# A change to a kernel

A Trainium2 kernel in raw Bass. Each change is traced through the code before it is run; then its result is given, and at the end why.

## The inputs

From the reference program:

~~~python
kernel_name = 'mk_gnn_preln_d1_gnn_r32_0dda8d'
_drawn_inputs = setup_inputs
def setup_inputs(seed: int=0):
    np.random.seed(seed)
    _w = jnp.asarray
    def _rec_inputs():
        import jax
        import jax.numpy as jnp
        _gk = jax.random.key(seed)
        x = -0.0001006 + 1 * jax.random.normal(jax.random.fold_in(_gk, 1), (3125, 96), jnp.float32)
        _s = jax.random.randint(jax.random.fold_in(_gk, 2), (50000,), 0, 3125, jnp.int32)
        _d = jax.random.randint(jax.random.fold_in(_gk, 3), (50000,), 0, 3125, jnp.int32)
        _loop = jnp.arange(3125, dtype=jnp.int32)
        src = jnp.concatenate([_s, _d, _loop])
        dst = jnp.concatenate([_d, _s, _loop])
        _o = jnp.argsort(dst, stable=True)
        src = src[_o]
        dst = dst[_o]
        edge_attr_17 = jax.random.uniform(jax.random.fold_in(_gk, 11), (103125, 17), jnp.float32, 0.0, 1)
        return (x, src, dst, edge_attr_17)
    x, src, dst, edge_attr_17 = _rec_inputs()
    def _L0_gnn_setup():
        import jax, jax.numpy as jnp
        import numpy as np
        N = 50000
        E = 25000
        D = 96
        ED = 17
        key = jax.random.key(seed)
        ks = jax.random.split(key, 12)
        x = jax.random.normal(ks[0], (N, D), dtype=jnp.float32)
        edge_index = jax.random.randint(ks[1], (2, E), 0, N, dtype=jnp.int64)
        edge_attr = jax.random.uniform(ks[2], (E, ED), dtype=jnp.float32)
        s = 1.0 / np.sqrt(ED)
        W1 = jax.random.uniform(ks[3], (D, ED), jnp.float32, -s, s)
        b1 = jax.random.uniform(ks[4], (D,), jnp.float32, -s, s)
        s = 1.0 / np.sqrt(D)
        W2 = jax.random.uniform(ks[5], (D, D), jnp.float32, -s, s)
        b2 = jax.random.uniform(ks[6], (D,), jnp.float32, -s, s)
        Ws = jax.random.uniform(ks[7], (D, D), jnp.float32, -s, s)
        bs = jax.random.uniform(ks[8], (D,), jnp.float32, -s, s)
        Wn = jax.random.uniform(ks[9], (D, D), jnp.float32, -s, s)
        bn = jax.random.uniform(ks[10], (D,), jnp.float32, -s, s)
        return {'x': x, 'edge_index': edge_index, 'edge_attr': edge_attr, 'W1': W1, 'b1': b1, 'W2': W2, 'b2': b2, 'Ws': Ws, 'bs': bs, 'Wn': Wn, 'bn': bn}
    _L0_gnn_all = _L0_gnn_setup()
    _L0_gnn_in = {k: v for k, v in _L0_gnn_all.items() if k in ('W1', 'b1', 'W2', 'b2', 'Ws', 'bs', 'Wn', 'bn')}
    del _L0_gnn_all
    return {'x': x, 'src': src, 'dst': dst, 'edge_attr_17': edge_attr_17, 'L0_gnn_W1': _L0_gnn_in['W1'], 'L0_gnn_b1': _L0_gnn_in['b1'], 'L0_gnn_W2': _L0_gnn_in['W2'], 'L0_gnn_b2': _L0_gnn_in['b2'], 'L0_gnn_Ws': _L0_gnn_in['Ws'], 'L0_gnn_bs': _L0_gnn_in['bs'], 'L0_gnn_Wn': _L0_gnn_in['Wn'], 'L0_gnn_bn': _L0_gnn_in['bn']}
def setup_inputs(seed=0):
    import zlib
    import numpy as np
    out = dict(_drawn_inputs(seed))
    spreads = {}
    factors = {}
    for name, (base, spread) in spreads.items():
        noise = np.random.default_rng([zlib.crc32(name.encode()), seed]).standard_normal(out[name].shape)
        drawn = base * np.exp(spread * noise) if base else spread * noise
        out[name] = jnp.asarray(drawn.astype(out[name].dtype))
    for name, factor in factors.items():
        out[name] = (out[name] * factor).astype(out[name].dtype)
    return out
~~~

## The kernel

This version passes the check below. Parts that the changes do not touch are left out, as marked.

~~~python
import concourse.bass as bass
from concourse import mybir
from contextlib import ExitStack
N, D, ED, E = 3125, 96, 17, 103125
P = 128
TILE = P
BLOCK = 4
HALF = 4
HTILES = BLOCK * HALF
UNIT = 2 * HALF
TILES = -(-E // TILE)
BLOCKS = -(-TILES // BLOCK)
UNITS = BLOCKS // UNIT
REST = BLOCKS - UNITS * UNIT
HALVES = -(-BLOCKS // HALF)
TPAD = HALVES * HTILES
PADS = TPAD * TILE - E
BPAD = HALVES * HALF
PEG = (3, 3)
BANKS = 2
RBUFS = 4
SLOTS = 2 * BLOCK
UPEG = sum(PEG)
PMAX = max(PEG)
WIN = 32
SWEEP = 512
SWEEPS = -(-N // SWEEP)
AGGW = SWEEPS * SWEEP
NP = 125
NC = N // NP
OWN_S, CHUNK_S, FINAL_S, STORE_S = 2, 4, 6, 7
LIMS = -(-(BLOCKS + UNIT) // UNIT)
CHUNKS = [(0, 9), (9, 17), (17, NC)]
SHARES = [(5, 4), (4, 4), (4, 4)]
assert [sum(n) for n in SHARES] == [c1 - c0 for c0, c1 in CHUNKS]
NPARTS = 3
RAW_BLOCKS = HALF
RAW = RAW_BLOCKS * BLOCK
A_PART = [0, 0, 0, 1, 1, 1, 2]
W_PART = [0, 1, 2, 0, 1, 2, 0]
KA = len(A_PART) * ED
KS = KA + NPARTS
KP = P
assert AGGW >= N + WIN and KS <= P and 0 < REST <= HALF and TILES - UNITS * UNIT * BLOCK <= HTILES - PMAX
PICKS = PMAX * TILE
PICK_ROW = TILE + 2
PICKS_LATE = 3
PAIR = 2
ROW_SLOTS = [(0, 16), (16, 28), (28, 36), (36, 48), (48, 56), (56, 72), (72, 80)]
ROW_TURNS = {4 + i: (80 + 4 * i, 84 + 4 * i) for i in range(PAIR * UNIT - 4)}
ROW_J = HTILES - PMAX - 1
ROW_TILES = [(2 * u + 1) * HTILES + ROW_J for u in range(3, UNITS, PAIR)]
ROW_GROUPS = len(ROW_TILES)
assert UNITS % PAIR == 1 and ROW_GROUPS == UNITS // PAIR - 1 and max(b for _, b in ROW_TURNS.values()) == TILE and HTILES - PMAX - ROW_J == 1
def peg_before(u, k):
    return UPEG * u + (0 if k else -PEG[0])
def peg_slices(k):
    work = [(j, c) for j in range(PEG[k]) for c in range(NC)]
    return [work[q * len(work) // HALF:(q + 1) * len(work) // HALF] for q in range(HALF)]
def peg_slot(k, q, slot):
    part = peg_slices(k)[q]
    return part[slot * len(part) // SLOTS:(slot + 1) * len(part) // SLOTS]
def picks_before(h, q):
    return HALF * (h - 1) + 1 + q
def peg_ends(k, q):
    return [j for j, c in peg_slices(k)[q] if c == NC - 1]
def peg_bank(k, j):
    return (j + k * PEG[0]) % BANKS
def peg_reuse(k, j):
    order = [peg_bank(a, b) for a in range(2) for b in range(PEG[a])] * 2
    at = UPEG + j + k * PEG[0]
    return next(d for d in range(1, at) if order[at - d] == order[at])
def gnn_layer(nc, x, src, src_rows, row_src, dst, attr, attr_rows, w1, w1_part, b1, w2, ws, wn, out):
    fp32, bf16, fp16, i32 = (mybir.dt.float32, mybir.dt.bfloat16, mybir.dt.float16, mybir.dt.int32)
    ALU = mybir.AluOpType
    ACT = mybir.ActivationFunctionType
    AX = mybir.AxisListType
    x_v = x.rearrange("(p c) f -> p c f", p=NP)
    x_rows = x.rearrange("(c p) f -> p c f", p=NP)
    h_dram = nc.dram_tensor("h_rows", [N, D], fp32, kind="Internal").ap()
    h_v = h_dram.rearrange("(p c) f -> p c f", p=NP)
    with ExitStack() as ctx:
        def sb(name, shape, dt=fp32):
            return ctx.enter_context(nc.sbuf_tensor(name, shape, dt))
        def sem(name):
            return ctx.enter_context(nc.semaphore(name))
        def bank(name, dt=fp32):
            return ctx.enter_context(nc.psum_tensor(name, [P, 2048 // mybir.dt.size(dt)], dt))
# ... lines 89 to 126 left out
        first = sb("first", [P, 1])
# ... lines 128 to 130 left out
        raw_stats = sb("raw_stats", [P, RAW, 6])
        raw_stat = sb("raw_stat", [P, 6, RAW])
        idx_sb = [sb(f"idx{k}", [P, HTILES], i32) for k in range(2)]
        srcb = [sb(f"srcb{k}", [NP, PICKS], i32) for k in range(2)]
        srcx = [sb(f"srcx{k}", [NP, PICKS], fp16) for k in range(2)]
        pick = [sb(f"pick{k}", [NP, NC, PMAX, PICK_ROW], bf16) for k in range(2)]
        nat = [sb(f"nat{k}", [P, HTILES, ED]) for k in range(2)]
        nat_r = sb("nat_r", [P, HTILES, ED])
        stack = [sb(f"stack{k}", [P, HTILES, KP], bf16) for k in range(2)]
# ... lines 140 to 142 left out
        g_sb = [sb(f"gathered{k}", [P, HTILES, D]) for k in range(2)]
# ... lines 144 to 154 left out
        ps_g = [bank(f"ps_g{k}") for k in range(BANKS)]
# ... lines 156 to 172 left out
        srcb_in = [sem(f"srcb_in{k}") for k in range(2)]
        nat_in = [sem(f"nat_in{k}") for k in range(2)]
        stackT_in = [sem(f"stackT_in{k}") for k in range(2)]
        srcx_done, pick_done, ahi_done, ar_done, amid_done, stack_done = (
            sem(n) for n in ("srcx_done", "pick_done", "ahi_done", "ar_done", "amid_done", "stack_done"))
        gathered = [sem(f"gathered_in{s}") for s in range(UNIT)]
# ... lines 179 to 182 left out
        peg_done, evac_done = sem("peg_done"), sem("evac_done")
# ... lines 184 to 187 left out
            sem("m_" + n) for n in ("nat", "idx", "gather", "t", "copy", "l1", "relu", "l2", "msg", "hot", "scat",
                                    "agg", "dst", "mask"))
        block = ctx.enter_context(nc.Block())
        def known(i):
            return isinstance(i, int)
        def wait_count(eng, s, count):
            if not (known(count) and count < 1):
                eng.wait_ge(s, count)
        def landed(u, s):
            if known(u) and u < 0:
                return 0
            k, q = s // HALF, s % HALF
            each = max(0, min(BLOCK, HTILES - PEG[k] - q * BLOCK))
            first = BLOCK if k == 0 else each
            if known(u) and u == UNITS:
                each_last = max(0, min(BLOCK, TILES - (UNITS * UNIT + s) * BLOCK))
                return 16 * (first + each * (UNITS - 1) + each_last)
            return 16 * first + 16 * each * u
        def unit_of(at):
            return PAIR * at[0] + 1 + at[1]
        def last_slot(eng, at):
            v, a = at
            if a == 0 and not (known(v) and v == 0):
                eng.wait_ge(row_copied, 16 * v)
            else:
                eng.wait_ge(gathered[UNIT - 1], 16 * v + 16 * (2 + a))
        def rows_free(eng, v):
            eng.wait_ge(row_idx_in, 16 * v + 16)
            eng.nop(nofuse=True)
            if known(v):
                eng.wait_ge(h_out, 32 * len(CHUNKS))
            else:
                eng.wait_ge(row_copied, 16 * v)
            eng.nop(nofuse=True)
        def row_numbers(engine, part):
            return nc.values_load_multi_w_load_instructions(
                row_idx[0:1, part[0]:part[1]], engines=[engine], min_val=0, max_val=N - 1,
                skip_runtime_bounds_check_because="node numbers of the edge list are below N")[1]
        def row_gathers(eng, part, rows):
            for p, r in zip(range(*part), rows):
                eng.dma_start(row_sb[p:p + 1, :], h_dram[bass.ds(r, 1), :]).then_inc(rows_in, 16)
        def next_block(u, s):
            return (u, s + 1) if s < UNIT - 1 else (u + 1, 0)
        def flag_on(eng):
            eng.wait_ge(flag_ready, 1)
            return eng.value_load(misfits[0:1, 0:1], min_val=0, max_val=TPAD * TILE)
        assert max(c for k in range(2) for j, c in peg_slices(k)[0]) < NC * (HALF - 1) // HALF
        NODE_TASKS = -(-NC // 4)
        NODE_EARLY = 5
        assert 2 < NODE_EARLY < NODE_TASKS <= NODE_EARLY + 2
# ... lines 238 to 243 left out
        def _(sp):
# ... lines 245 to 248 left out
            def load_attr(u, k):
                h = 2 * u + k
                wait_count(sp, ar_done, h - 1)
                sp.dma_start(nat[k][:, :, :], attr[h]).then_inc(nat_in[k], 16)
            def load_half(u, k, at=None, parts=(None, None), first=None):
                h = 2 * u + k
                wait_count(sp, srcx_done, h - 1)
                if not (known(u) and h == 0):
                    last_tiles = src_rows[bass.ds(h * HTILES + HTILES - PMAX, PMAX), :]
                    sp.dma_start(srcb[k][:, :], last_tiles.rearrange("t e -> (t e)").unsqueeze(0)
                                 .broadcast_to([NP, PICKS])).then_inc(srcb_in[k], 16)
                if not known(u) or u > 0:
                    load_attr(u + k, 1 - k)
                if parts[0] is not None:
                    row_gathers(sp, parts[0], row_numbers(mybir.EngineType.SP, parts[0]))
                for q in range(HALF):
                    if at is not None and HALF * k + q == UNIT - 1:
                        last_slot(sp, at)
                    else:
                        wait_count(sp, gathered[HALF * k + q], landed(u - 1, HALF * k + q))
                    sp.nop(nofuse=True)
                sp.dma_start(idx_sb[k][:, :], src[h]).then_inc(idx_in[k], 16)
# ... lines 271 to 274 left out
            def deliver(v, k, j):
                u = PAIR * v + 1
                sp.wait_ge(rows_in, 16 * TILE * v)
                sp.nop(nofuse=True)
                sp.wait_ge(msg_done, HALF * (2 * u + k - 1))
                sp.nop(nofuse=True)
                sp.dma_start(g_sb[k][:, j, :], row_sb[:, :]).then_inc(row_copied, 16)
            def transpose(u, k):
                h = 2 * u + k
                sp.wait_ge(stack_done, h + 1)
                sp.nop(nofuse=True)
                wait_count(sp, l1_done, HALF * (h - 1))
                sp.nop(nofuse=True)
                sp.dma_start_transpose(stackT[k][:, :, :], stack[k][:, :, :].rearrange("p t f -> p (t f)")
                                       ).then_inc(stackT_in[k], 16)
# ... lines 290 to 310 left out
            def pair(v):
                u = unit_of((v, 0))
                transpose(u, 1)
                if not (known(v) and v == 0):
                    deliver(v, 1, ROW_J)
                rows = not (known(v) and v == ROW_GROUPS)
                slots = ROW_SLOTS if rows else [None] * len(ROW_SLOTS)
                if rows:
                    sp.dma_start(row_idx[:, :], row_src[:, bass.ds(TILE * v, TILE)]).then_inc(row_idx_in, 16)
                load_half(u + 1, 0, (v, 0), (None, slots[0]), first=v if rows else None)
                transpose(u + 1, 0)
                load_half(u + 1, 1, (v, 0), slots[1:3])
                transpose(u + 1, 1)
                load_half(u + 2, 0, (v, 1), slots[3:5])
                transpose(u + 2, 0)
                load_half(u + 2, 1, (v, 1), slots[5:7])
# ... lines 327 to 338 left out
                def load_tile(t):
                    wait_count(sp, m_gather, 16 * t)
                    sp.dma_start(idx_one[:, :], src_rows[bass.ds(t, 1), :].rearrange("t p -> p t")
                                 ).then_inc(m_idx, 16)
                    wait_count(sp, m_t, t)
                    sp.dma_start(nat_one[:, :], attr_rows[bass.ds(t * TILE, TILE), :]).then_inc(m_nat, 16)
# ... lines 345 to 352 left out
        def _(pool):
            pool.memset(ones[:, :], 1.0).then_inc(ones_set, 1)
            pool.iota(diff[:, :], [[1, P]], base=0, channel_multiplier=-1).then_inc(iota_set, 1)
            pool.iota(first_i[:, :], [[1, 1]], base=0, channel_multiplier=NC).then_inc(iota_set, 1)
            pool.iota(iota_i[:, :], [[1, SWEEP]], base=0, channel_multiplier=0).then_inc(iota_set, 1)
            pool.iota(lim_i[:, :], [[NP, LIMS], [0, UNIT]], base=-NP, channel_multiplier=0).then_inc(iota_set, 1)
            def gather(u, k, tiles, rows=h_dram):
                pool.wait_ge(idx_in[k], 16 * u + 16)
                wait_count(pool, msg_done, HALF * (2 * u + k - 1))
                pool.nop(nofuse=True)
                for j in range(tiles):
                    pool.indirect_dma_start(
                        g_sb[k][:, j, :], None, rows[:, :],
                        bass.IndirectOffsetOnAxis(ap=idx_sb[k][:, j:j + 1], axis=0)
                    ).then_inc(gathered[HALF * k + j // BLOCK], 16)
            gather(0, 0, HTILES, rows=x)
            pool.wait_ge(h_out, 32 * len(CHUNKS))
            gather(0, 1, HTILES - PEG[1])
            with pool.Fori(1, 1 + PAIR) as u:
                gather(u, 0, HTILES - PEG[0])
                gather(u, 1, HTILES - PEG[1])
            with pool.Fori(1 + PAIR, UNITS, PAIR) as u:
                gather(u, 0, HTILES - PEG[0])
                gather(u, 1, HTILES - PEG[1] - 1)
                gather(u + 1, 0, HTILES - PEG[0])
                gather(u + 1, 1, HTILES - PEG[1])
            gather(UNITS, 0, TILES - UNITS * UNIT * BLOCK)
            with pool.If(flag_on(pool) > 0):
                pool.wait_ge(msg_done, BLOCKS)
                def gather_tile(t):
                    wait_count(pool, m_msg, t)
                    pool.wait_ge(m_idx, 16 * t + 16)
                    pool.nop(nofuse=True)
                    pool.indirect_dma_start(
                        g_sb[0][:, 0, :], None, h_dram[:, :],
                        bass.IndirectOffsetOnAxis(ap=idx_one[:, :], axis=0)).then_inc(m_gather, 16)
                gather_tile(0)
                with pool.Fori(1, TILES) as t:
# ... lines 391 to 394 left out
            def attr_hi(u, k):
                act.wait_ge(nat_in[k], 16 * u + 16)
                wait_count(act, stackT_in[k], 16 * u)
                a.copy(stack[k][:, :, 0:3 * ED].rearrange("p t (n f) -> p t n f", n=3),
                       nat[k][:, :, :].unsqueeze(2).broadcast_to([P, HTILES, 3, ED])).then_inc(ahi_done, 1)
            def attr_mid(u, k):
                act.wait_ge(ar_done, 2 * u + k + 1)
                a.copy(stack[k][:, :, 3 * ED:6 * ED].rearrange("p t (n f) -> p t n f", n=3),
                       nat_r[:, :, :].unsqueeze(2).broadcast_to([P, HTILES, 3, ED])).then_inc(amid_done, 1)
# ... lines 404 to 426 left out
            def relu(u, s):
                b = UNIT * u + s
                act.wait_ge(l1_done, b + 1)
                wait_count(act, l2_done, b + 1 - RBUFS)
                a.activation(r_sb[s % RBUFS][0:D, :], ps_l1[s % 2][0:D, :], ACT.Relu).then_inc(relu_done, 1)
            def own_copy(c):
                act.wait_ge(l2_done, UNIT * c + FINAL_S)
                a.copy(own_chunk[:, :], hT[:, bass.ds(c * NP, NP)]).then_inc(own_done, 1)
            def store(c):
                act.wait_ge(fin_done, c + 1)
                act.dma_start(out[bass.ds(c * NP, NP), :], fin_sb[:, :]).then_inc(row_io, 16)
            def node_evacuate(i):
                act.wait_ge(node_ps, i + 1)
                n = min(4, NC - 4 * i)
                a.copy(hT_v[:, :, 4 * i:4 * i + n],
                       ps_g[i % 2][0:D, 0:n * NP].rearrange("p (c n) -> p n c", c=n)).then_inc(node_sb, 1)
            def turn(u, s, last=False, part=None):
                k, q = s // HALF, s % HALF
                early = known(u) and u == 0 and s < HALF
                if part is not None:
                    rows = row_numbers(mybir.EngineType.Activation, part)
                if not (last and s == REST - 1):
                    relu(*next_block(u, s))
                if early and s + 1 < RAW_BLOCKS:
                    raw_normalize(s + 1)
                if q == 1 and not last:
                    attr_hi(u + 1, k)
                if q == 2 and not last:
                    attr_mid(u + 1, k)
                if s == OWN_S and not (known(u) and u == 0):
                    own_copy(u - 1)
                if s == STORE_S and not (known(u) and u == 0):
                    store(u - 1)
                if part is not None:
                    row_gathers(act, part, rows)
            def raw_normalize(q):
                for j in range(q * BLOCK, (q + 1) * BLOCK):
                    last = a.activation(g_sb[0][:, j, :], g_sb[0][:, j, :], ACT.Relu, bias=raw_stat[:, 0, j:j + 1],
                                        scale=raw_stat[:, 3, j:j + 1])
                last.then_inc(raw_done, 1)
# ... lines 467 to 484 left out
            def pair(v):
                u = unit_of((v, 0))
                for i in range(PAIR * UNIT):
                    rows = not (known(v) and v == ROW_GROUPS)
                    if rows and i == min(ROW_TURNS):
                        rows_free(act, v)
                    turn(u + i // UNIT, i % UNIT, part=ROW_TURNS.get(i) if rows else None)
# ... lines 492 to 501 left out
                def tile_step(t):
                    act.wait_ge(m_t, t + 1)
                    wait_count(act, m_l1, t)
                    a.copy(natT_one[:, :], one_t).then_inc(m_copy, 1)
                    act.wait_ge(m_l1, t + 1)
                    wait_count(act, m_l2, t)
                    a.activation(r_sb[0][0:D, 0:TILE], one_l1, ACT.Relu,
                                 bias=b1_sb[:, 0:1]).then_inc(m_relu, 1)
# ... lines 510 to 513 left out
        def _(pe):
# ... lines 515 to 520 left out
            def node_task(i):
                wait_count(pe, node_sb, i - 1)
                for c in range(min(4, NC - 4 * i)):
                    last = nc.tensor.transpose(ps_g[i % 2][0:D, c * NP:(c + 1) * NP], h_sb[:, 4 * i + c, :],
                                               ident[0:NP, 0:NP])
                last.then_inc(node_ps, 1)
# ... lines 527 to 533 left out
            def final(c):
                pe.wait_ge(own_done, c + 1)
                mm(ps_fin, own_chunk[:, :], ws_sb[:, :], start=True, stop=False)
                if known(c) and c == NC - 1:
                    pe.wait_ge(agg_done, BLOCKS)
                    mm(ps_fin, aggT[:, c * NP:(c + 1) * NP], wn_sb[:, :], start=False, stop=True).then_inc(fin_ps, 1)
                else:
                    pe.wait_ge(chunk_done, c + 1)
                    mm(ps_fin, agg_chunk[:, :], wn_sb[:, :], start=False, stop=True).then_inc(fin_ps, 1)
            def layer1(u, s):
                b = UNIT * u + s
                k, q = s // HALF, s % HALF
                if q == 0:
                    pe.wait_ge(stackT_in[k], 16 * u + 16)
                wait_count(pe, relu_done, b - 1)
                mm(ps_l1[s % 2][0:D, :], w1_s[:, :],
                   stackT[k][0:KS, q * BLOCK:(q + 1) * BLOCK, :].rearrange("k t e -> k (t e)"),
                   start=True, stop=True).then_inc(l1_done, 1)
            def layer2(u, s, j):
                b = UNIT * u + s
                if j == 0:
                    pe.wait_ge(relu_done, b + 1)
                    wait_count(pe, msg_done, b - 1)
                    if s == FINAL_S - 1 and not (known(u) and u == 0):
                        final(u - 1)
                    if known(u) and u == 1 and s == HALF:
                        pe.wait_ge(outside_ready, 1)
                        for i in range(2):
                            total = mm(ps_count, outside[:, i:i + 1], ones[:, 0:1], start=(i == 0), stop=(i == 1))
                        total.then_inc(count_ps, 1)
                last = mm(ps_l2[s % 2][:, j * D:(j + 1) * D], r_sb[s % RBUFS][:, j * TILE:(j + 1) * TILE],
                          w2_sb[:, :], start=True, stop=True)
                if j == BLOCK - 1:
                    last.then_inc(l2_done, 1)
            def scatter(u, s, j):
                b = UNIT * u + s
                if j == 0:
                    pe.wait_ge(msg_done, b + 1)
                    pe.wait_ge(hot_done, b + 1)
                    wait_count(pe, agg_done, b - 1)
                last = mm(ps_ag[s % 2][0:D, 0:WIN], msg[s % 2][:, j, :], hot[s % 2][:, j, :],
                          start=(j == 0), stop=(j == BLOCK - 1))
                if j == BLOCK - 1:
                    last.then_inc(scat_done, 1)
            def gather(u, s, slot):
                k, q = s // HALF, s % HALF
                if q == 0 and slot == 0:
                    pe.wait_ge(pick_done, picks_before(2 * u + k, HALF - 1))
                if q == 1 and slot == 0:
                    pe.wait_ge(pick_done, picks_before(2 * u + k, HALF))
                for j, c in peg_slot(k, q, slot):
                    ps = ps_g[peg_bank(k, j)]
                    if c == 0:
                        wait_count(pe, evac_done, peg_before(u, k) + j - peg_reuse(k, j) + 1)
                    at = PMAX - PEG[k] + j
                    last = mm(ps[:, 0:NPARTS * D], pick[k][:, c, at, 0:TILE],
                              h_part[:, c].rearrange("p n f -> p (n f)"), start=(c == 0), stop=(c == NC - 1))
                    if c == NC - 1:
                        last.then_inc(peg_done, 1)
            def turn(u, s, last=False):
                early = known(u) and u == 0 and s < HALF
                if not (last and s == REST - 1):
                    layer1(*next_block(u, s))
                for j in range(BLOCK):
                    if not (known(u) and UNIT * u + s < 1):
                        layer2(*((u, s - 1) if s >= 1 else (u - 1, s + UNIT - 1)), j)
                    if not (early or last):
                        gather(u, s, j)
                for j in range(BLOCK):
                    if not (known(u) and UNIT * u + s < 2):
                        scatter(*((u, s - 2) if s >= 2 else (u - 1, s + UNIT - 2)), j)
                    if not (early or last):
                        gather(u, s, BLOCK + j)
            for s in range(UNIT):
                if s == 0:
                    layer1(0, 0)
                if s == HALF:
                    pe.wait_ge(h_parts, 1)
                    pe.wait_ge(node_sb, NODE_TASKS)
                turn(0, s)
            for s in range(UNIT):
                turn(1, s)
            with pe.Fori(2, UNITS) as u:
                for s in range(UNIT):
                    turn(u, s)
            for s in range(REST):
                turn(UNITS, s, last=True)
            for j in range(BLOCK):
# ... lines 622 to 652 left out
        def _(dve):
            v = nc.vector
            steps = [0]
            def step(ins):
                steps[0] += 1
                ins.then_inc(v_step, 1)
                dve.wait_ge(v_step, steps[0])
            def attr_r(u, k):
                h = 2 * u + k
                dve.wait_ge(ahi_done, h + 1)
                wait_count(dve, amid_done, h)
                wait_count(dve, stack_done, h)
                v.tensor_tensor(nat_r[:, :, :], nat[k][:, :, :], stack[k][:, :, 0:ED],
                                ALU.subtract).then_inc(ar_done, 1)
            def attr_lo(u, k):
                h = 2 * u + k
                dve.wait_ge(amid_done, h + 1)
                v.tensor_tensor(stack[k][:, :, 6 * ED:7 * ED], nat_r[:, :, :], stack[k][:, :, 3 * ED:4 * ED],
                                ALU.subtract).then_inc(stack_done, 1)
# ... lines 672 to 714 left out
            dve.wait_ge(base_ps, 1)
            v.tensor_scalar(base_b[:, :], ps_l2[0][:, 0:BPAD], 0.0, None, ALU.max).then_inc(base_read, 1)
            dve.wait_ge(base_read, 1)
            step(v.tensor_copy(base_i[:, :], base_b[0:1, :]))
# ... lines 719 to 721 left out
            def src_offsets(u, k):
                h = 2 * u + k
                dve.wait_ge(srcb_in[k], 16 * (u + k))
                wait_count(dve, pick_done, picks_before(h - 1, 0))
                v.tensor_scalar(srcx[k][:, :], srcb[k][:, :], first[0:NP, 0:1], None,
                                ALU.subtract).then_inc(srcx_done, 1)
                dve.wait_ge(srcx_done, h + 1)
            def picks(u, k, q, part):
                h = 2 * u + k
                if q == 0 and part == 0:
                    wait_count(dve, peg_done, peg_before(u - 1, k) + PEG[k])
                cols = slice((PMAX - PEG[k]) * TILE, PICKS)
                c0, c1 = NC * q // HALF, NC * (q + 1) // HALF
                mid = c1 - PICKS_LATE
                for c in range(mid, c1) if part else range(c0, mid):
                    last = v.tensor_scalar(pick[k][:, c, PMAX - PEG[k]:PMAX, 0:TILE],
                                           srcx[k][:, cols].rearrange("p (j e) -> p j e", e=TILE), float(c), None,
                                           ALU.is_equal)
                if part:
                    last.then_inc(pick_done, 1)
            def message(u, s, pos=None):
                b, k, q = UNIT * u + s, s // HALF, s % HALF
                dve.wait_ge(l2_done, b + 1)
                if pos is not None and s == UNIT - 1:
                    last_slot(dve, pos)
                else:
                    dve.wait_ge(gathered[s], landed(u, s))
                if q == HALF - 1:
                    wait_count(dve, evac_done, peg_before(u, k) + PEG[k])
                wait_count(dve, scat_done, b - 1)
                if s == FINAL_S - 1 and not (known(u) and u == 0):
                    finish(u - 1)
                if known(u) and u == 0 and s < RAW_BLOCKS:
                    dve.wait_ge(raw_done, s + 1)
                if known(u) and u == 1 and s == HALF:
                    dve.wait_ge(count_ps, 1)
                    dve.wait_ge(early_sum, 1)
                    v.tensor_scalar(misfits[:, :], ps_count, float(-PADS), n_early[:, 0:1],
                                    ALU.add, ALU.add).then_inc(flag_ready, 1)
                v.tensor_tensor(msg[s % 2][:, :, :],
                                ps_l2[s % 2][:, 0:BLOCK * D].rearrange("p (j f) -> p j f", j=BLOCK),
                                g_sb[k][:, q * BLOCK:(q + 1) * BLOCK, :], ALU.mult).then_inc(msg_done, 1)
            def evacuate(u, k, j):
                dve.wait_ge(peg_done, peg_before(u, k) + j + 1)
                wait_count(dve, msg_done, HALF * (2 * u + k))
                v.tensor_reduce(g_sb[k][:, HTILES - PEG[k] + j, :],
                                ps_g[peg_bank(k, j)][:, 0:NPARTS * D].rearrange("p (n f) -> p f n", n=NPARTS),
                                AX.X, ALU.add).then_inc(evac_done, 1)
            def one_hot(u, s):
                b = UNIT * u + s
                wait_count(dve, scat_done, b - 1)
                v.tensor_tensor(hot[s % 2][:, :, :],
                                local[:, bass.ds(b * BLOCK, BLOCK)].unsqueeze(2).broadcast_to([P, BLOCK, WIN]),
                                iota_f[:, 0:WIN].unsqueeze(1).broadcast_to([P, BLOCK, WIN]),
                                ALU.is_equal).then_inc(hot_done, 1)
            def window(u, s):
                return dve.value_load(base_i[0:1, bass.ds(UNIT * u + s, 1)], min_val=0, max_val=N - 1)
            def aggregate(u, s, at):
                b = UNIT * u + s
                dve.wait_ge(scat_done, b + 1)
                wait_count(dve, agg_done, b)
                win = aggT[:, bass.ds(at, WIN)]
                v.tensor_tensor(win, win, ps_ag[s % 2][0:D, 0:WIN], ALU.add).then_inc(agg_done, 1)
            def turn(u, s, last=False, pos=None):
                k, q = s // HALF, s % HALF
                if pos is not None and s == 0:
                    pos = (pos[0], 0) if pos[1] else (pos[0] - 1, 1) if not known(u) or u > 1 else None
                nu, nk = (u, 1) if s < HALF else (u + 1, 0)
                pu, ps = (u, s - 1) if s else (u - 1, UNIT - 1)
                qu, qs = (u, s - 2) if s >= 2 else (u - 1, s + UNIT - 2)
                adds = not (known(u) and UNIT * u + s < 2)
                before = not (known(u) and UNIT * u + s == 0)
                more = not last and not (known(u) and u == UNITS)
                eu, ek, eq = (u, k, q - 1) if q else (u, 0, HALF - 1) if k else (u - 1, 1, HALF - 1)
                if q == 0:
                    for j in peg_ends(ek, eq) if not known(eu) or 0 < 2 * eu + ek else []:
                        evacuate(eu, ek, j)
                if before:
                    message(pu, ps, pos)
                if q == 0 and more:
                    src_offsets(nu, nk)
                if before:
                    one_hot(pu, ps)
                if more:
                    picks(nu, nk, q, 0)
                if adds:
                    at = window(qu, qs)
                if more:
                    picks(nu, nk, q, 1)
                if s == CHUNK_S + 1 and not (known(u) and u == 0):
                    dve.wait_ge(chunk_done, u)
                if adds:
                    aggregate(qu, qs, at)
                if s == CHUNK_S and not (known(u) and u == 0):
                    chunk(u - 1)
                if 0 < q < HALF - 1:
                    for j in peg_ends(k, q) if not (last or known(u) and 2 * u + k == 0) else []:
                        evacuate(u, k, j)
                if q == 2 and more:
                    attr_r(u + 1, k)
                if q == 3 and more:
                    attr_lo(u + 1, k)
                if known(u) and u == 1 and s == 1:
                    late_destinations()
            def chunk(c):
                dve.wait_ge(agg_done, UNIT * c + UNIT + CHUNK_S - 1)
                dve.wait_ge(l2_done, UNIT * c + FINAL_S)
                v.tensor_copy(agg_chunk[:, :], aggT[:, bass.ds(c * NP, NP)]).then_inc(chunk_done, 1)
            def finish(c):
                dve.wait_ge(fin_ps, c + 1)
                dve.wait_ge(row_io, 32 + 16 * c)
                v.scalar_tensor_tensor(fin_sb[:, :], ps_fin, 0.0, x_sb[:, bass.ds(c, 1), :].rearrange("p c f -> p (c f)"),
                                       ALU.max, ALU.add).then_inc(fin_done, 1)
            def raw_statistics():
                tiles = slice(0, RAW)
# ... lines 837 to 888 left out
            def pair(n):
                for a in range(PAIR):
                    for s in range(UNIT):
                        turn(unit_of((n, a)), s, pos=(n, a))
# ... lines 893 to 906 left out
                def mask(ins):
                    masks[0] += 1
                    ins.then_inc(m_mask, 1)
                    dve.wait_ge(m_mask, masks[0])
# ... lines 911 to 943 left out
def kernel(x, src, dst, edge_attr_17, L0_gnn_W1, L0_gnn_b1, L0_gnn_W2, L0_gnn_b2, L0_gnn_Ws, L0_gnn_bs,
# ... lines 945 to 948 left out
    def padded(a, fill):
        a = np.asarray(a)
        return np.concatenate([a, np.full((PADS, *a.shape[1:]), fill, a.dtype)])
    def by_half(a, fill, more=0):
        a = padded(a, fill)
        a = np.concatenate([a, np.full((more * HTILES * TILE, *a.shape[1:]), fill, a.dtype)])
        return np.ascontiguousarray(a.reshape(HALVES + more, HTILES, TILE, *a.shape[1:]).swapaxes(1, 2))
    src_rows, dst_h = padded(src, 0).reshape(TPAD, TILE), by_half(dst, -1)
# ... lines 957 to 975 left out
    args = [nc.dram_tensor(n, a.shape, mybir.dt.from_np(a.dtype), kind="ExternalInput").ap()
            for n, a in arrays.items()]
    out = nc.dram_tensor("out_rows", [N, D], mybir.dt.float32, kind="ExternalOutput").ap()
# ... lines 979 to 982 left out
~~~

## The check

Each version is built for the chip and then run in the instruction-level simulator with its race detector on. The run must end, and the outputs must be finite and agree with the reference within bounds. A version can fail by a data race, a semaphore race, a deadlock, NaN or inf, wrong values, a read of memory that it has not written, or a refusal by the build. The simulator fills memory that was never written with NaN and refuses most reads of bytes that still belong to an earlier tile.

## Change 1, to the kernel above

~~~diff
--- before.py
+++ after.py
@@ -16,12 +16,11 @@
 TPAD = HALVES * HTILES
 PADS = TPAD * TILE - E
 BPAD = HALVES * HALF
-PEG = (3, 3)
+PEG = 3
+PEGS = (3, 4)
 BANKS = 2
 RBUFS = 4
 SLOTS = 2 * BLOCK
-UPEG = sum(PEG)
-PMAX = max(PEG)
 WIN = 32
 SWEEP = 512
 SWEEPS = -(-N // SWEEP)
@@ -41,35 +40,50 @@
 KA = len(A_PART) * ED
 KS = KA + NPARTS
 KP = P
-assert AGGW >= N + WIN and KS <= P and 0 < REST <= HALF and TILES - UNITS * UNIT * BLOCK <= HTILES - PMAX
-PICKS = PMAX * TILE
+assert AGGW >= N + WIN and KS <= P and 0 < REST <= HALF and TILES - UNITS * UNIT * BLOCK <= HTILES - max(PEGS)
 PICK_ROW = TILE + 2
 PICKS_LATE = 3
 PAIR = 2
 ROW_SLOTS = [(0, 16), (16, 28), (28, 36), (36, 48), (48, 56), (56, 72), (72, 80)]
 ROW_TURNS = {4 + i: (80 + 4 * i, 84 + 4 * i) for i in range(PAIR * UNIT - 4)}
-ROW_J = HTILES - PMAX - 1
+ROW_J = HTILES - PEG - 1
 ROW_TILES = [(2 * u + 1) * HTILES + ROW_J for u in range(3, UNITS, PAIR)]
 ROW_GROUPS = len(ROW_TILES)
-assert UNITS % PAIR == 1 and ROW_GROUPS == UNITS // PAIR - 1 and max(b for _, b in ROW_TURNS.values()) == TILE and HTILES - PMAX - ROW_J == 1
-def peg_before(u, k):
-    return UPEG * u + (0 if k else -PEG[0])
-def peg_slices(k):
-    work = [(j, c) for j in range(PEG[k]) for c in range(NC)]
+assert UNITS % PAIR == 1 and ROW_GROUPS == UNITS // PAIR - 1 and max(b for _, b in ROW_TURNS.values()) == TILE and PEGS == (PEG, BLOCK) and ROW_J % BLOCK == 0
+PAIR_PEG = 2 * PAIR * PEG + 1
+def known(i):
+    return isinstance(i, int)
+def place(u):
+    return (u - 1) // PAIR, (u - 1) % PAIR
+def before(at):
+    return (at[0], at[1] - 1) if at[1] else (at[0] - 1, PAIR - 1)
+def behind(at):
+    return (at[0], at[1] + 1) if at[1] < PAIR - 1 else (at[0] + 1, 0)
+def peg(at, k):
+    return PEGS[1] if at[1] == k == 1 and not (known(at[0]) and at[0] < 0) else PEG
+def peg_before(at, k):
+    n, a = at
+    return 0 if known(n) and n < 0 else PAIR_PEG * n + PEG * (1 + 2 * a + k)
+def peg_after(at, k):
+    n, a = at
+    return 0 if known(n) and n < 0 and (n, a, k) != (-1, 1, 1) else peg_before(at, k) + peg(at, k)
+def peg_slices(at, k):
+    work = [(j, c) for j in range(peg(at, k)) for c in range(NC)]
     return [work[q * len(work) // HALF:(q + 1) * len(work) // HALF] for q in range(HALF)]
-def peg_slot(k, q, slot):
-    part = peg_slices(k)[q]
-    return part[slot * len(part) // SLOTS:(slot + 1) * len(part) // SLOTS]
+def peg_slot(at, k, q, slot):
+    part, idle = peg_slices(at, k)[q], int(at[1] == k == q == 0)
+    n = SLOTS - idle
+    return part[(slot - idle) * len(part) // n:(slot - idle + 1) * len(part) // n] if slot >= idle else []
 def picks_before(h, q):
     return HALF * (h - 1) + 1 + q
-def peg_ends(k, q):
-    return [j for j, c in peg_slices(k)[q] if c == NC - 1]
-def peg_bank(k, j):
-    return (j + k * PEG[0]) % BANKS
-def peg_reuse(k, j):
-    order = [peg_bank(a, b) for a in range(2) for b in range(PEG[a])] * 2
-    at = UPEG + j + k * PEG[0]
-    return next(d for d in range(1, at) if order[at - d] == order[at])
+def peg_ends(at, k, q):
+    return [j for j, c in peg_slices(at, k)[q] if c == NC - 1]
+def peg_bank(at, k, j):
+    n, a = at
+    first = 1 if known(n) and n < 0 else 0
+    return (PEG * (2 * a + k) + first + j) % BANKS
+def peg_reuse(at, k, j):
+    return 1 if at[1] == k == j == 0 else BANKS
 def gnn_layer(nc, x, src, src_rows, row_src, dst, attr, attr_rows, w1, w1_part, b1, w2, ws, wn, out):
     fp32, bf16, fp16, i32 = (mybir.dt.float32, mybir.dt.bfloat16, mybir.dt.float16, mybir.dt.int32)
     ALU = mybir.AluOpType
@@ -131,9 +145,9 @@
         raw_stats = sb("raw_stats", [P, RAW, 6])
         raw_stat = sb("raw_stat", [P, 6, RAW])
         idx_sb = [sb(f"idx{k}", [P, HTILES], i32) for k in range(2)]
-        srcb = [sb(f"srcb{k}", [NP, PICKS], i32) for k in range(2)]
-        srcx = [sb(f"srcx{k}", [NP, PICKS], fp16) for k in range(2)]
-        pick = [sb(f"pick{k}", [NP, NC, PMAX, PICK_ROW], bf16) for k in range(2)]
+        srcb = [sb(f"srcb{k}", [NP, PEGS[k] * TILE], i32) for k in range(2)]
+        srcx = [sb(f"srcx{k}", [NP, PEGS[k] * TILE], fp16) for k in range(2)]
+        pick = [sb(f"pick{k}", [NP, NC, PEGS[k], PICK_ROW], bf16) for k in range(2)]
         nat = [sb(f"nat{k}", [P, HTILES, ED]) for k in range(2)]
         nat_r = sb("nat_r", [P, HTILES, ED])
         stack = [sb(f"stack{k}", [P, HTILES, KP], bf16) for k in range(2)]
@@ -188,8 +202,6 @@
             sem("m_" + n) for n in ("nat", "idx", "gather", "t", "copy", "l1", "relu", "l2", "msg", "hot", "scat",
                                     "agg", "dst", "mask"))
         block = ctx.enter_context(nc.Block())
-        def known(i):
-            return isinstance(i, int)
         def wait_count(eng, s, count):
             if not (known(count) and count < 1):
                 eng.wait_ge(s, count)
@@ -197,8 +209,10 @@
             if known(u) and u < 0:
                 return 0
             k, q = s // HALF, s % HALF
-            each = max(0, min(BLOCK, HTILES - PEG[k] - q * BLOCK))
+            each = max(0, min(BLOCK, HTILES - PEG - q * BLOCK))
             first = BLOCK if k == 0 else each
+            if s == UNIT - 1:
+                return 16 * first + 16 * each * min(u, 1)
             if known(u) and u == UNITS:
                 each_last = max(0, min(BLOCK, TILES - (UNITS * UNIT + s) * BLOCK))
                 return 16 * (first + each * (UNITS - 1) + each_last)
@@ -207,10 +221,10 @@
             return PAIR * at[0] + 1 + at[1]
         def last_slot(eng, at):
             v, a = at
-            if a == 0 and not (known(v) and v == 0):
+            if a == 0 and known(v) and v == 0:
+                eng.wait_ge(gathered[UNIT - 1], landed(1, UNIT - 1))
+            elif a == 0:
                 eng.wait_ge(row_copied, 16 * v)
-            else:
-                eng.wait_ge(gathered[UNIT - 1], 16 * v + 16 * (2 + a))
         def rows_free(eng, v):
             eng.wait_ge(row_idx_in, 16 * v + 16)
             eng.nop(nofuse=True)
@@ -231,7 +245,8 @@
         def flag_on(eng):
             eng.wait_ge(flag_ready, 1)
             return eng.value_load(misfits[0:1, 0:1], min_val=0, max_val=TPAD * TILE)
-        assert max(c for k in range(2) for j, c in peg_slices(k)[0]) < NC * (HALF - 1) // HALF
+        assert max(c for at in ((0, 0), (0, 1)) for k in range(2) for j, c in peg_slices(at, k)[0] if peg(at, k) == PEG
+                   ) < NC * (HALF - 1) // HALF
         NODE_TASKS = -(-NC // 4)
         NODE_EARLY = 5
         assert 2 < NODE_EARLY < NODE_TASKS <= NODE_EARLY + 2
@@ -254,9 +269,9 @@
                 h = 2 * u + k
                 wait_count(sp, srcx_done, h - 1)
                 if not (known(u) and h == 0):
-                    last_tiles = src_rows[bass.ds(h * HTILES + HTILES - PMAX, PMAX), :]
+                    last_tiles = src_rows[bass.ds(h * HTILES + HTILES - PEGS[k], PEGS[k]), :]
                     sp.dma_start(srcb[k][:, :], last_tiles.rearrange("t e -> (t e)").unsqueeze(0)
-                                 .broadcast_to([NP, PICKS])).then_inc(srcb_in[k], 16)
+                                 .broadcast_to([NP, PEGS[k] * TILE])).then_inc(srcb_in[k], 16)
                 if not known(u) or u > 0:
                     load_attr(u + k, 1 - k)
                 if parts[0] is not None:
@@ -367,15 +382,16 @@
                     ).then_inc(gathered[HALF * k + j // BLOCK], 16)
             gather(0, 0, HTILES, rows=x)
             pool.wait_ge(h_out, 32 * len(CHUNKS))
-            gather(0, 1, HTILES - PEG[1])
-            with pool.Fori(1, 1 + PAIR) as u:
-                gather(u, 0, HTILES - PEG[0])
-                gather(u, 1, HTILES - PEG[1])
+            gather(0, 1, HTILES - PEG)
+            gather(1, 0, HTILES - PEG)
+            gather(1, 1, HTILES - PEG)
+            gather(2, 0, HTILES - PEG)
+            gather(2, 1, HTILES - PEGS[1])
             with pool.Fori(1 + PAIR, UNITS, PAIR) as u:
-                gather(u, 0, HTILES - PEG[0])
-                gather(u, 1, HTILES - PEG[1] - 1)
-                gather(u + 1, 0, HTILES - PEG[0])
-                gather(u + 1, 1, HTILES - PEG[1])
+                gather(u, 0, HTILES - PEG)
+                gather(u, 1, HTILES - PEG - 1)
+                gather(u + 1, 0, HTILES - PEG)
+                gather(u + 1, 1, HTILES - PEGS[1])
             gather(UNITS, 0, TILES - UNITS * UNIT * BLOCK)
             with pool.If(flag_on(pool) > 0):
                 pool.wait_ge(msg_done, BLOCKS)
@@ -575,22 +591,21 @@
                           start=(j == 0), stop=(j == BLOCK - 1))
                 if j == BLOCK - 1:
                     last.then_inc(scat_done, 1)
-            def gather(u, s, slot):
+            def gather(u, s, slot, at):
                 k, q = s // HALF, s % HALF
                 if q == 0 and slot == 0:
                     pe.wait_ge(pick_done, picks_before(2 * u + k, HALF - 1))
                 if q == 1 and slot == 0:
                     pe.wait_ge(pick_done, picks_before(2 * u + k, HALF))
-                for j, c in peg_slot(k, q, slot):
-                    ps = ps_g[peg_bank(k, j)]
+                for j, c in peg_slot(at, k, q, slot):
+                    ps = ps_g[peg_bank(at, k, j)]
                     if c == 0:
-                        wait_count(pe, evac_done, peg_before(u, k) + j - peg_reuse(k, j) + 1)
-                    at = PMAX - PEG[k] + j
-                    last = mm(ps[:, 0:NPARTS * D], pick[k][:, c, at, 0:TILE],
+                        wait_count(pe, evac_done, peg_before(at, k) + j - peg_reuse(at, k, j) + 1)
+                    last = mm(ps[:, 0:NPARTS * D], pick[k][:, c, PEGS[k] - peg(at, k) + j, 0:TILE],
                               h_part[:, c].rearrange("p n f -> p (n f)"), start=(c == 0), stop=(c == NC - 1))
                     if c == NC - 1:
                         last.then_inc(peg_done, 1)
-            def turn(u, s, last=False):
+            def turn(u, s, last=False, at=None):
                 early = known(u) and u == 0 and s < HALF
                 if not (last and s == REST - 1):
                     layer1(*next_block(u, s))
@@ -598,24 +613,26 @@
                     if not (known(u) and UNIT * u + s < 1):
                         layer2(*((u, s - 1) if s >= 1 else (u - 1, s + UNIT - 1)), j)
                     if not (early or last):
-                        gather(u, s, j)
+                        gather(u, s, j, at)
                 for j in range(BLOCK):
                     if not (known(u) and UNIT * u + s < 2):
                         scatter(*((u, s - 2) if s >= 2 else (u - 1, s + UNIT - 2)), j)
                     if not (early or last):
-                        gather(u, s, BLOCK + j)
+                        gather(u, s, BLOCK + j, at)
             for s in range(UNIT):
                 if s == 0:
                     layer1(0, 0)
                 if s == HALF:
                     pe.wait_ge(h_parts, 1)
                     pe.wait_ge(node_sb, NODE_TASKS)
-                turn(0, s)
-            for s in range(UNIT):
-                turn(1, s)
-            with pe.Fori(2, UNITS) as u:
-                for s in range(UNIT):
-                    turn(u, s)
+                turn(0, s, at=place(0))
+            def pair(n):
+                for a in range(PAIR):
+                    for s in range(UNIT):
+                        turn(unit_of((n, a)), s, at=(n, a))
+            pair(0)
+            with pe.Fori(1, UNITS // PAIR) as n:
+                pair(n)
             for s in range(REST):
                 turn(UNITS, s, last=True)
             for j in range(BLOCK):
@@ -726,15 +743,16 @@
                 v.tensor_scalar(srcx[k][:, :], srcb[k][:, :], first[0:NP, 0:1], None,
                                 ALU.subtract).then_inc(srcx_done, 1)
                 dve.wait_ge(srcx_done, h + 1)
-            def picks(u, k, q, part):
-                h = 2 * u + k
+            def picks(u, k, q, part, at):
+                count = peg(at, k)
                 if q == 0 and part == 0:
-                    wait_count(dve, peg_done, peg_before(u - 1, k) + PEG[k])
-                cols = slice((PMAX - PEG[k]) * TILE, PICKS)
+                    wait_count(dve, peg_done, peg_after(before(at), k))
+                rows = slice(PEGS[k] - count, PEGS[k])
+                cols = slice(rows.start * TILE, rows.stop * TILE)
                 c0, c1 = NC * q // HALF, NC * (q + 1) // HALF
                 mid = c1 - PICKS_LATE
                 for c in range(mid, c1) if part else range(c0, mid):
-                    last = v.tensor_scalar(pick[k][:, c, PMAX - PEG[k]:PMAX, 0:TILE],
+                    last = v.tensor_scalar(pick[k][:, c, rows, 0:TILE],
                                            srcx[k][:, cols].rearrange("p (j e) -> p j e", e=TILE), float(c), None,
                                            ALU.is_equal)
                 if part:
@@ -747,7 +765,7 @@
                 else:
                     dve.wait_ge(gathered[s], landed(u, s))
                 if q == HALF - 1:
-                    wait_count(dve, evac_done, peg_before(u, k) + PEG[k])
+                    wait_count(dve, evac_done, peg_after(pos or place(0), k))
                 wait_count(dve, scat_done, b - 1)
                 if s == FINAL_S - 1 and not (known(u) and u == 0):
                     finish(u - 1)
@@ -761,11 +779,11 @@
                 v.tensor_tensor(msg[s % 2][:, :, :],
                                 ps_l2[s % 2][:, 0:BLOCK * D].rearrange("p (j f) -> p j f", j=BLOCK),
                                 g_sb[k][:, q * BLOCK:(q + 1) * BLOCK, :], ALU.mult).then_inc(msg_done, 1)
-            def evacuate(u, k, j):
-                dve.wait_ge(peg_done, peg_before(u, k) + j + 1)
+            def evacuate(u, at, k, j):
+                dve.wait_ge(peg_done, peg_before(at, k) + j + 1)
                 wait_count(dve, msg_done, HALF * (2 * u + k))
-                v.tensor_reduce(g_sb[k][:, HTILES - PEG[k] + j, :],
-                                ps_g[peg_bank(k, j)][:, 0:NPARTS * D].rearrange("p (n f) -> p f n", n=NPARTS),
+                v.tensor_reduce(g_sb[k][:, HTILES - peg(at, k) + j, :],
+                                ps_g[peg_bank(at, k, j)][:, 0:NPARTS * D].rearrange("p (n f) -> p f n", n=NPARTS),
                                 AX.X, ALU.add).then_inc(evac_done, 1)
             def one_hot(u, s):
                 b = UNIT * u + s
@@ -784,39 +802,45 @@
                 v.tensor_tensor(win, win, ps_ag[s % 2][0:D, 0:WIN], ALU.add).then_inc(agg_done, 1)
             def turn(u, s, last=False, pos=None):
                 k, q = s // HALF, s % HALF
+                at = pos or place(0)
                 if pos is not None and s == 0:
                     pos = (pos[0], 0) if pos[1] else (pos[0] - 1, 1) if not known(u) or u > 1 else None
                 nu, nk = (u, 1) if s < HALF else (u + 1, 0)
                 pu, ps = (u, s - 1) if s else (u - 1, UNIT - 1)
                 qu, qs = (u, s - 2) if s >= 2 else (u - 1, s + UNIT - 2)
                 adds = not (known(u) and UNIT * u + s < 2)
-                before = not (known(u) and UNIT * u + s == 0)
+                inside = not (known(u) and UNIT * u + s == 0)
+                pat = at if s < HALF else behind(at)
+                four = peg(at, k) == PEGS[1] and not last
                 more = not last and not (known(u) and u == UNITS)
-                eu, ek, eq = (u, k, q - 1) if q else (u, 0, HALF - 1) if k else (u - 1, 1, HALF - 1)
+                eu, ek, eat = (u, 0, at) if k else (u - 1, 1, before(at))
                 if q == 0:
-                    for j in peg_ends(ek, eq) if not known(eu) or 0 < 2 * eu + ek else []:
-                        evacuate(eu, ek, j)
-                if before:
+                    for j in peg_ends(eat, ek, HALF - 1) if not known(eu) or 0 < 2 * eu + ek else []:
+                        evacuate(eu, eat, ek, j)
+                if inside:
                     message(pu, ps, pos)
+                if q and four:
+                    for j in peg_ends(at, k, q - 1):
+                        evacuate(u, at, k, j)
                 if q == 0 and more:
                     src_offsets(nu, nk)
-                if before:
+                if inside:
                     one_hot(pu, ps)
                 if more:
-                    picks(nu, nk, q, 0)
+                    picks(nu, nk, q, 0, pat)
                 if adds:
-                    at = window(qu, qs)
+                    win = window(qu, qs)
                 if more:
-                    picks(nu, nk, q, 1)
+                    picks(nu, nk, q, 1, pat)
                 if s == CHUNK_S + 1 and not (known(u) and u == 0):
                     dve.wait_ge(chunk_done, u)
                 if adds:
-                    aggregate(qu, qs, at)
+                    aggregate(qu, qs, win)
                 if s == CHUNK_S and not (known(u) and u == 0):
                     chunk(u - 1)
-                if 0 < q < HALF - 1:
-                    for j in peg_ends(k, q) if not (last or known(u) and 2 * u + k == 0) else []:
-                        evacuate(u, k, j)
+                if 0 < q < HALF - 1 and not four:
+                    for j in peg_ends(at, k, q) if not (last or known(u) and 2 * u + k == 0) else []:
+                        evacuate(u, at, k, j)
                 if q == 2 and more:
                     attr_r(u + 1, k)
                 if q == 3 and more:
~~~

### Trace

1. Hunks in order.
- Constants: `PEG = 3`, `PEGS = (3, 4)`; `UPEG`, `PMAX` and `PICKS` go; `ROW_J` stays 12; `PAIR_PEG = 13`.
- Helpers take `at = (n, a)`: `peg_before`, `peg_after`, `peg_slices`, `peg_slot`, `peg_bank`, `peg_reuse`.
- `srcb[1]`, `srcx[1]`, `pick[1]` grow to four rows.
- `landed` gets a slot 7 rule; `last_slot` loses its wait for `a == 1`.
- The assert on `peg_slices(...)[0]` now covers only halves with `peg == PEG`.
- SP loads `PEGS[k]` tiles. Pool unrolls units 1 and 2 and gathers 12 tiles in half 1 of even units from 2.
- PE: `gather` takes `at`; the loop runs over pairs.
- DVE: `picks` and `evacuate` take `at`, while `message` and `turn` keep `pos`; evacuation gets a `four` branch.

2. Constants. TILES = 806, BLOCKS = 202, UNITS = 25, REST = 2. The asserts ask 6 <= 12, `PEGS == (3, 4)` and 12 % 4 == 0; all hold. PE runs unit 0, `pair(0)` = units 1 and 2, then n = 1..11 = units 3..24. Every unit occurs once.

3. Do the peg numbers join? Unit 0 half 1, at (-1, 1): 0..2. (0,0): 3..5 and 6..8. (0,1): 9..11 and 12..15. (1,0) starts at 13 + 3 = 16. The last pair, n = 11, ends at 143 + 12 + 4 = 159, and before (12,0) the formula gives 156 + 3 = 159. The counts join.

4. Banks. Pegs 0..2 use 0,1,0. Pegs 3..5 use 0,1,0; 6..8 use 1,0,1; 9..11 use 0,1,0; 12..15 use 1,0,1,0; 16 uses 0. Is the repeated bank guarded? Pegs 3 and 16 have `peg_reuse` 1, so peg 16 waits `evac_done >= 16`, which includes peg 15. Peg 17 on bank 1 waits for the same 16, stronger than peg 14 requires. No bank is overwritten before its evacuation.

5. Could those waits deadlock? Three pegs finish in q = 1, 2, 3 (items 24, 49, 74 with cuts at 18, 37, 56). Four finish in q = 0..3 (cuts at 25, 50, 75). The `four` branch evacuates j = 0, 1, 2 in q = 1, 2, 3 and the last at the next q = 0. Peg 14 starts in PE turn s = 6 and requires peg 12, evacuated in DVE turn 5 after `message(u, 4)`, whose `l2_done` comes from PE turn 5. The PE has issued what DVE waits for, so no cycle appears. The idle first slot still splits all 18 items over seven slots.

6. Slot 7. Pool increments `gathered[7]` for units 0 and 1 only, total 32. `landed(0, 7)` = 16 and `landed(1, 7)` = 32. For a = 1, tiles 12..15 are all pegs, so there is no DMA to await. `message(2, 7)` runs with pos (n-1, 1), n = 1, and waits `evac_done >= 12 + 4 = 16`: all four rows are in `g_sb[1]`. `idx_sb[1]` has only 12 gathers outstanding, covered by slots 4..6.

7. `g_sb[1][:, 12]` across writers: unit 2 evacuation, then row delivery for unit 3, which waits `msg_done >= 4 * 6 = 24`, all of unit 2. The unit 4 evacuation waits `msg_done >= 36`, past `message(3, 7)`, which itself waits `row_copied`. Ordered.

8. Names and rows. `srcb[1]` holds tiles 12..15. A half of three uses rows 1..3, i.e. tiles 13..15, in `picks` and `gather` alike. Reuse of `pick[1]` by unit 3 waits `peg_after((0, 1), 1)` = 16 through `before`, correct. `pick[1]` grows by 25 * 130 * 2 = 6500 bytes and `srcb[1]` and `srcx[1]` by 768; a total cannot be formed as allocations are left out.

9. Are the picks complete before the PE reads them? The PE waits at q = 0 `picks_before(h, HALF - 1)` = 4h and at q = 1 `picks_before(h, HALF)` = 4h + 1. `picks` increments once per q, starting at half 1. Printed increments give 4h after all of half h, which would make the first wait complete. But is there one earlier increment? `src_offsets(0, 1)` has h = 1, increments `srcx_done` once and then waits `srcx_done >= 2`; the passing code therefore has an unprinted first increment of `srcx_done` standing for half 0.

10. The same reading for `pick_done` makes `picks_before(h, q)` literally the count before part q of half h: 1 + 4(h - 1) + q. Then 4h means parts 0..2, columns c < 18, and 4h + 1 means all 25. The old assert says exactly that: q = 0 may use only c < `NC * 3 // 4` = 18, and a second wait at q = 1 would otherwise ask for the next half's work. The increment itself is in left-out lines, so this is an inference from two printed constants and the assert.

11. Follow it for unit 2, half 1 (h = 5). `peg_slices((0, 1), 1)[0]` is c = 0..24 for j = 0. Slots 6 and 7 of PE turn s = 4 read `pick[1][:, 18..24, 0, :]`. DVE writes these in its turn s = 3 through `picks(2, 1, 3, ...)`, followed by the increment to 21. PE has waited for 20 only; the wait for 21 sits at q = 1. The narrowed assert skips this half.

12. Does another wait order it? In PE turn 4, `scatter(2, 2)` requires `msg_done` and `hot_done` 19; both come in DVE turn 3 before `picks` part 0. `agg_done >= 17` comes from turn 2. Peg 12 waits `evac_done >= 11`, i.e. peg 10, evacuated in turn 2. `layer1` waits only on `relu_done`, whose chain reaches PE and ACT; `stackT_in` depends on `attr_lo` of unit 1. Nothing reaches the end of `picks` for q = 3. The engines are ordered only by semaphores, as the Trainium skill's architecture page states. The read is unordered with the write, and recurs in each even unit.

13. Other places: the PE tail calls no `gather` with `at=None`; `min(u, 1)` is met with known u on the printed paths. DVE tail arguments are in left-out lines.

14. Weighing: slots, banks, peg counts and row delivery close. The uncovered access is the PE read of columns 18..24 of the four-row half against DVE's last picks. The forecast is a data race on `pick[1]`, first in unit 2; the remaining doubt is the unprinted first increment of `pick_done`.

Verdict before the run: it fails with a data race (chance of passing: 13 in 100).

### Result

The version failed with a data race.

~~~text
RaceCondition: Single-core race (core 0)
READ(pick1) without proper synchronization with prior op WRITE(pick1) which is DVE instruction #306, but this READ is only synchronized with DVE instructions through #305.
Prior Instruction I-5876 : DVE TensorScalarPtr out=[dt.bfloat16@pick1_set+9360:[[13000, 125], [130, 4], [1, 128]]] in=[dt.float16@srcx1_set:[[512, 125], [1, 512]], 18] op0=AluOpType.is_equal reverse0=False op1=AluOpType.bypass reverse1=False apply_transpose=False is_tensor_scalar_addr=False is_scalar_tensor_tensor=False is_tensor_tensor_scan=False negate_second_output=False 
Current Instruction I-4087 :  PE Matmult out=[dt.float32@ps_g1_set:[[512, 128], [1, 288]]] in=[dt.bfloat16@h_part_set+5184:[[7200, 125], [1, 288]], dt.bfloat16@pick1_set+9360:[[13000, 125], [1, 128]]] start_tensor_calc=False stop_tensor_calc=False tile_size=(128, 128) tile_position=(0, 0) 
~~~

## Trying a fix

Step 11 found this: offset 9360 is 18 * 4 * 130, so `pick1` row 0, column 18; bank `ps_g1` fits peg 12, and DVE #306 is the scalar-18 pick. The full-count wait must precede column 18 itself, which keeps columns 0 to 17 early.

~~~diff
--- before.py
+++ after.py
@@ -596,7 +596,7 @@
                 if q == 0 and slot == 0:
                     pe.wait_ge(pick_done, picks_before(2 * u + k, HALF - 1))
-                if q == 1 and slot == 0:
-                    pe.wait_ge(pick_done, picks_before(2 * u + k, HALF))
                 for j, c in peg_slot(at, k, q, slot):
+                    if j == 0 and c == NC * (HALF - 1) // HALF:
+                        pe.wait_ge(pick_done, picks_before(2 * u + k, HALF))
                     ps = ps_g[peg_bank(at, k, j)]
                     if c == 0:
~~~

Three-row halves reach `j == 0`, `c == 18` first in q = 1, slot 0, so their wait stays put. The four-row half reaches it in q = 0, slot 6. DVE turn 3 finishes those picks with needs met by PE turn 3, so the PE waiting in turn 4 closes no cycle. No memory or count is added. A second fault hidden behind the race, perhaps in the left-out DVE tail, is the remaining risk. Chance of passing: 88 in 100.

The patched version passed the check.

The patched version passed, which confirms the missing order on `pick[1]`. It was not run on a chip. The patch cures the fault: it hangs the full-count wait on column 18 itself, and three-row halves still meet it at q = 1, slot 0. No order beyond need is added, and columns 0 to 17 of the four-row half keep their early start. The change stays whole, and the printed lines show no other place to mend.

## Why change 1 failed

The rule: before a matmul reads a column of `pick[k]`, the PE must have passed a wait that is ordered after the write of that column; in these lines, for columns 18..24 in slots 6 and 7 of the four-row half, only a `pick_done` count that includes the column's part gives that order. The count 4h covers columns below 18; the rest need 4h + 1.

In the passing kernel the old assert protected these lines. It held the q = 0 slice of every half below column 18, so the second wait at q = 1 came in time.

The Trainium skill's architecture page says that engines synchronise only through semaphores, so a chip could multiply whatever bytes row 0 of `pick[1]` held before (not run).

The trace in hindsight. The forecast was right. Step 11 decided it by placing columns 18..24 in slots 6 and 7 under a wait for 20, and step 12 by testing the other waits.

Steps 9 and 10 rested on an unprinted first increment of `pick_done`, inferred from `srcx_done` and the assert; the result settles that doubt, since 4h would otherwise have meant a finished half. Step 13 left the DVE tail arguments open, and step 8 the space total; the patched version, whose patch touches neither, shows that both pass the check.

To carry over. When a change moves more work into an earlier slice of a consumer whose producer signals in parts, recompute the highest index each slice reads against the count awaited there and the order that other waits give, and check any case that a narrowed assert now leaves out.
